# A change to a kernel

A Trainium2 kernel in raw Bass. Each change is traced through the code before it is run; then its result is given, and at the end why.

## The inputs

From the reference program:

~~~python
kernel_name = 'mk_conv_preact_d4_conv_nchw64_2818c5'
~~~

The reference program's inputs, by name, type and shape:

~~~text
x: float32 [8, 64, 96, 96]
L0_conv_W_qkv: float32 [384, 64]
L0_conv_W_out: float32 [64, 128]
L0_conv_b_out: float32 [64]
L0_conv_gamma: float32 [64]
L0_conv_beta: float32 [64]
L1_conv_W_off: float32 [128, 64, 3, 3]
L1_conv_W_conv: float32 [64, 64, 3, 3]
L1_conv_b_conv: float32 [64]
L2_conv_weight: float32 [64, 64, 3, 3]
L2_conv_bias: float32 [64]
L3_conv_weight: float32 [64, 64, 3, 3]
L3_conv_bias: float32 [64]
L3_conv_cm_weight: float32 [27, 72, 3, 3]
L3_conv_cm_bias: float32 [27]
~~~

## The kernel

This version passes the check below. Parts that the changes do not touch are left out, as marked.

~~~python
from contextlib import ExitStack
import concourse.bass as bass
from concourse import mybir
ALU = mybir.AluOpType
ACT = mybir.ActivationFunctionType
AX = mybir.AxisListType
F32 = mybir.dt.float32
I32 = mybir.dt.int32
C = 64
HW = 96
TOK = HW * HW
PAD1 = HW + 2
PAD2 = HW + 4
CHUNK = 1024
NCHUNK = TOK // CHUNK
TILES = TOK // 128
ROWS = 4
RT = HW // ROWS
RN = ROWS * HW
KK = 9
R = 2
DROWS = 8
DN = DROWS * HW
STEP_W = HW + 2 * R - 1
GROUPS = TILES // 2
STEPS = 4
GN = 256
NG = 2
META = 4 * (KK + 4 * KK)
TAB_W = HW + 3
TAB_H = HW + 2
TAB = TAB_H * TAB_W
DIRECTIONS = ((0, 1), (1, -1), (1, 0), (1, 1))
PLANE = 20 * 512
CUT = 80
PIECES = PAD2 * PAD2 // CUT
PARTS = 4
CREDIT = 8
EPS = 1e-5
G_NORM = NCHUNK
G_TAPS = (G_NORM + 1, G_NORM + 1 + 12)
G_CONV = (G_TAPS[1] + 6, G_TAPS[1] + 10)
assert G_CONV[1] + 4 == GROUPS
PLACES = {0: ((), (), (), (), (), ()),
          1: (((0, 0),), (), ((0, 1),), ((0, 2),), ((0, 3),), ((0, None),)),
          2: (((0, 0), (0, 1)), ((0, 2),), ((0, 3),), ((0, None), (1, 0), (1, 1)), ((1, 2), (1, 3)), ((1, None),))}
PART_ORDER = (2, 1, 3, 0)
DVE_SUMS = {1: (), 2: ((0, 1), (1, 1), (1, 3))}
CONV_PLACES = ((0,), (1,), (), (2,), (3,), (None,))
SUM_PLACES = ((0,), (), (), (1,), (), (), (2,), (), (3,), (), (), (None,))
FAR_BITS = 0x40000000
assert R == 2
class Chain:
    def __init__(self, engine, sem):
        self.engine, self.sem, self.count, self.before = engine, sem, 0, None
    def after(self):
        if self.before is not None:
            self.engine.wait_ge(*self.before)
            self.before = None
        return self.engine
    def own(self, instruction):
        instruction.then_inc(self.sem, 1)
        self.count += 1
        self.before = (self.sem, self.count)
        return self.before
    def named(self, instruction, sem, value):
        instruction.then_inc(sem, 1)
        self.before = (sem, value)
        return self.before
    def at(self, earlier):
        self.engine.wait_ge(*earlier)
        return self.engine
    def restart(self):
        if self.before is not None:
            self.after()
            self.engine.sem_inc(self.sem, 1)
        if self.count:
            self.engine.sem_clear(self.sem)
        self.count = 0
def build(nc, x, Wqkv, Wout, b_out, gamma, beta, Woff, Wconv, b_conv, W2, b2, W3, b3, Wcm, bcm, out):
    NB = x.shape[0]
    NP = NB // 2
    xin = x.rearrange("b c h w -> (b c) (h w)")
    xout = out.rearrange("b c h w -> (b c) (h w)")
    with ExitStack() as ctx:
        def sb(name, shape, dt=F32):
            return ctx.enter_context(nc.sbuf_tensor(name, shape, dt))
        def dram(name, shape):
            return nc.dram_tensor(name, shape, F32, kind="Internal").ap()
        def sem(name):
            s = ctx.enter_context(nc.semaphore(name))
            sems.append(s)
            return s
# ... lines 94 to 102 left out
        T = sb("work", [128, 12 * DN + (DROWS + 2 * R) * STEP_W])
        ident = sb("ident", [128, 128])
# ... lines 105 to 137 left out
        tabst = sb("tabst", [HW, 2, 2, 5, C])
        metas = sb("metas", [128, 2, META])
        G = sb("gathered_corners", [128, NG, KK, 4 * C])
        V = sb("sampled", [128, 2, KK * C])
        W = sb("weighted_corners", [128, 4, KK * C])
        VT = sb("sampled_by_channel", [128, 2, 5, GN])
        res = sb("res", [128, GN])
        ob = sb("ob", [128, GN])
        ps = ctx.enter_context(nc.psum_tensor("ps", [128, 8, 512], F32))
        setup_dma, setup_pool, setup_v, setup_pe, setup_a = map(sem, ("setup_dma", "setup_pool", "setup_v", "setup_pe", "setup_a"))
        dve_own, act_own = sem("dve_own"), sem("act_own")
        x_loaded = sem("x_loaded")
        gn_in, gn_avg, gn_var, gn_sd, gn_ready = map(sem, ("gn_in", "gn_avg", "gn_var", "gn_sd", "gn_ready"))
        staged, k_mm, k_sub, k_exp, k_norm, q_mm, q_max, q_exp, q_tr, q_cp = map(sem, (
            "staged", "k_mm", "k_sub", "k_exp", "k_norm", "q_mm", "q_max", "q_exp", "q_tr", "q_cp"))
        m_mm, m_cp, t1_mm, t1_cp, at_mm, at_cp, y_mm, y_cp = map(sem, (
            "m_mm", "m_cp", "t1_mm", "t1_cp", "at_mm", "at_cp", "y_mm", "y_cp"))
        y_scaled, x1_ready, x1_stored, xn1_ready = map(sem, ("y_scaled", "x1_ready", "x1_stored", "xn1_ready"))
        off_mm, off_read, clipped, parts_x, hats_y, hat_used, u_max, max_tr, deformed = map(sem, (
            "off_mm", "off_read", "clipped", "parts_x", "hats_y", "hat_used", "u_max", "max_tr", "deformed"))
        x1_back, conv_mm, conv_added = map(sem, ("x1_back", "conv_mm", "conv_added"))
        xn2_ready, c2_sum, c2_copied, c2_mm, c2_added = map(sem, ("xn2_ready", "c2_sum", "c2_copied", "c2_mm", "c2_added"))
        x3_stored, xn3_ready = sem("x3_stored"), sem("xn3_ready")
        n_copied, n_squared, n_tr, tab_cp, borders, cst_zeroed = map(sem, (
            "n_copied", "n_squared", "n_tr", "tab_cp", "borders", "cst_zeroed"))
        dots_loaded, norm_floor, norm_root, cos_made, cos_stored = map(sem, (
            "dots_loaded", "norm_floor", "norm_root", "cos_made", "cos_stored"))
        tab_put = (sem("tab_put0"), sem("tab_put1"))
        cos_put = (sem("cos_put0"), sem("cos_put1"))
        prods, cos_mm, cos_cp = map(sem, ("prods", "cos_mm", "cos_cp"))
        cs_loaded = (sem("cs_loaded0"), sem("cs_loaded1"))
        om_mm, om_cp, om_tr, om_tcp = map(sem, ("om_mm", "om_cp", "om_tr", "om_tcp"))
        sig_in, mask_made, meta_made, meta_put = map(sem, ("sig_in", "mask_made", "meta_made", "meta_put"))
        meta_loaded = (sem("meta_loaded0"), sem("meta_loaded1"))
        gathered = [sem(f"gathered{i}") for i in range(NG)]
        gather_may_start = sem("gather_may_start")
        weighted, transposed, vt_copied, proj_done, group_added, res_loaded, out_stored = map(sem, (
            "weighted", "transposed", "vt_copied", "proj_done", "group_added", "res_loaded", "out_stored"))
        x_flat1, x_flat2 = R1[:, 0:TOK], R2[:, 0:TOK]
        pad2_1 = R1[:, :].rearrange("p (h w) -> p h w", w=PAD2)
        pad1_2 = R2[:, :].rearrange("p (h w) -> p h w", w=PAD1)
        xs = T[:, 0:CHUNK]
        ek = T[:, CHUNK:3 * CHUNK]
        eq = T[:, 3 * CHUNK:5 * CHUNK]
# ... lines 182 to 196 left out
        M = TILES // PARTS * 2 * KK
        coordinate_slots = [R1[:, q * M:(q + 1) * M] for q in range(7)]
        meta_all = R1[:, 7 * M:7 * M + GROUPS * META]
        norm2 = T[0:PIECES, 6000 + 8 * CUT:6000 + 18 * CUT]
        def rows(v):
            return v.rearrange("p (h w) -> p h w", w=HW)
        def setup():
# ... lines 204 to 243 left out
            with nc.Block() as block:
                @block.sync
                def _(sp):
                    for dst, src in loads:
                        sp.dma_start(dst, src).then_inc(setup_dma, 16)
                    sp.wait_ge(setup_v, 1)
                    for dst, src in stores:
                        sp.dma_start(dst, src).then_inc(setup_a, 16)
                    sp.wait_ge(setup_a, 16 * len(stores))
# ... lines 253 to 255 left out
                    def band(m, size, value, width=128):
                        chain.own(chain.after().memset(m, value))
                        v = m.rearrange("p (g d) -> p g d", d=size)
                        chain.own(chain.after().affine_select(out=v, in_=v, pattern=[[-size, width // size], [0, size]],
                                                              compare_op=ALU.is_ge, fill=0.0, base=0, channel_multiplier=1))
                        chain.own(chain.after().affine_select(out=v, in_=v, pattern=[[size, width // size], [0, size]],
                                                              compare_op=ALU.is_ge, fill=0.0, base=size - 1, channel_multiplier=-1))
# ... lines 263 to 277 left out
                POOL_OPS = 4 * 3 + 6
# ... lines 279 to 357 left out
                def _(pe):
                    pe.wait_ge(setup_pool, POOL_OPS)
                    pe.wait_ge(setup_v, 2)
                    for q, (src, cols, copies) in enumerate(steps):
                        if q >= 8:
                            pe.wait_ge(setup_v, 2 + q - 7)
                        m = src.shape[1]
                        pe.matmul(ps[0:m, q % 8, 0:cols], src, ident[0:cols, 0:cols], start=True, stop=True).then_inc(setup_pe, 1)
                    pe.wait_ge(setup_v, 2 + len(steps))
                    for i in range(2):
                        mm = pe.matmul(ps[0:96, 0, 64 * i:64 * i + 64], w2rep[:, i].rearrange("p r m -> p (r m)"), ident[0:C, 0:C],
# ... lines 369 to 372 left out
                def _(sp):
                    for s in sems:
                        sp.sem_clear(s)
        def cosine_weights():
            pieces = []
            for dx in range(3):
                for i in range(2):
                    for dy in range(3):
                        pieces.append((wcs[dx * 8 + i * 4:dx * 8 + i * 4 + 4, dy, 27 * i:27 * i + 27],
                                       Wcm[:, C + 4:C + 8, dy, dx].rearrange("o c -> c o")))
                        for k in range(4):
                            r = 24 + k * 6 + dx * 2 + i
                            pieces.append((wcs[r:r + 1, dy, 27 * i:27 * i + 27],
                                           Wcm[:, C + 3 - k:C + 4 - k, dy, dx].rearrange("o c -> c o")))
            return pieces
        def program(block, p, prepare, sample):
            before = p - 1
            tiles_groups = (2, 1) if sample else (0, 0)
            scale, shift = small[:, 0:1], small[:, 1:2]
            gm = small[:, 2:4]
            var, sd = small[:, 4:5], small[:, 5:6]
            mv, tmp1 = small[:, 6:8], small[:, 8:9]
            mx, mxrow = small[:, 9:10], small[0:1, 10:11]
            c_out, c_gamma, c_beta, c_conv, c_b2, c_b3 = (chan[:, j:j + 1] for j in range(6))
            if prepare:
# ... lines 398 to 400 left out
                metap = meta_dram[bass.ds(p * 128, 128), :]
            if sample:
                x3_before = x3_dram[bass.ds(before * 128, 128), :]
                meta_before = meta_dram[bass.ds(before * 128, 128), :]
                out_before = xout[bass.ds(before * 128, 128), :]
            tabp = table.rearrange("(i h w) c -> i h w c", i=2, h=TAB_H)
            def conv_rhs(view, border, r, dy, dx, count=ROWS):
                return view[:, bass.ds(r + (border + dy), count), border + dx:border + dx + HW]
            @block.sync
            def _(sp):
                if sample:
                    def load_meta(g, slot):
                        sp.dma_start(metas[:, slot, :], meta_before[:, bass.ds(g * META, META)]).then_inc(meta_loaded[slot], 16)
                    def group(g, e, last):
                        sp.dma_start(res[:, :], x3_before[:, bass.ds(g * GN, GN)]).then_inc(res_loaded, 16)
                        if not last:
                            sp.wait_ge(weighted, g * STEPS + CREDIT)
                            load_meta(g + 1, 1 - e)
                        sp.wait_ge(group_added, g + 2)
                        sp.dma_start(out_before[:, bass.ds(g * GN, GN)], ob[:, :]).then_inc(out_stored, 16)
                    load_meta(0, 0)
                    with sp.Fori(0, GROUPS // 2 - 1) as j:
                        for e in range(2):
                            group(j * 2 + e, e, False)
                    group(GROUPS - 2, 0, False)
                    group(GROUPS - 1, 1, True)
                    sp.wait_ge(out_stored, 16 * (GROUPS + 1))
                if not prepare:
                    return
                if not sample:
                    pieces = cosine_weights()
                    with nc.allow_non_contiguous_dma(reason="a few hundred words, once"):
                        for dst, src in pieces:
                            sp.dma_start(dst, src).then_inc(res_loaded, 16)
                    sp.wait_ge(res_loaded, 16 * len(pieces))
# ... lines 436 to 484 left out
            def _(pool):
                if not sample:
                    return
                with pool.Fori(0, GROUPS // 2) as j:
                    for e in range(2):
                        idx = metas[:, e, 0:STEPS * KK].bitcast(I32)
                        pool.wait_ge(meta_loaded[e], j * 16 + 16)
                        for s in range(STEPS):
                            pool.wait_ge(weighted, j * (2 * STEPS) + (e * STEPS + s + 1 - NG + CREDIT))
                            pool.sem_inc(gather_may_start, 1)
                            for k in range(KK):
                                pool.indirect_dma_start(
# ... lines 497 to 500 left out
            def _(v):
                ch = Chain(v, dve_own)
                def group_norm(q, tiles, eps, affine=False):
                    ch.own(ch.after().bn_aggr(mv, bst[:, 0:tiles, :].rearrange("p t s -> p (t s)")))
                    ch.own(ch.after().tensor_tensor(tmp1, mv[:, 0:1], mv[:, 0:1], ALU.mult))
# ... lines 506 to 510 left out
                    ch.own(ch.after().tensor_tensor(tmp1, gm[:, 1:2], tmp1, ALU.subtract))
                    ch.named(ch.after().tensor_scalar(var, tmp1, 0.0, eps, ALU.max, ALU.add), gn_var, q + 1)
                    v.wait_ge(gn_sd, q + 1)
                    ch.own(ch.after().reciprocal(scale, sd))
# ... lines 515 to 521 left out
                def normalize_lower(out, in_, ready):
                    ch.own(ch.after().tensor_scalar(out[:, HW // 2:, :], in_[:, HW // 2:, :], scale, shift, ALU.mult, ALU.add))
                    ch.after()
                    v.nop().then_inc(ready, 1)
                def zero_border(view, border, side):
                    ch.own(ch.after().memset(view[:, 0:border, :], 0.0))
                    ch.own(ch.after().memset(view[:, side - border:side, :], 0.0))
                    ch.own(ch.after().memset(view[:, border:side - border, 0:border], 0.0))
                    ch.own(ch.after().memset(view[:, border:side - border, side - border:side], 0.0))
                def weigh(g, slot, s, sum_on_pe):
                    b = s % NG
                    v.wait_ge(gathered[b], g * (KK * 16 * STEPS // NG) + KK * 16 * (s // NG + 1))
                    Gs = G[:, b].rearrange("p k (q c) -> p (k q) c", c=C)
                    Gq = G[:, b].rearrange("p k (q c) -> p q k c", c=C)
                    w = metas[:, slot, STEPS * KK + s * 4 * KK:STEPS * KK + (s + 1) * 4 * KK] if isinstance(slot, int) else \
                        metas[:].rearrange("p e m -> p (e m)")[:, bass.ds(slot * META + (STEPS * KK + s * 4 * KK), 4 * KK)]
                    if sum_on_pe:
                        v.wait_ge(transposed, g * STEPS + (s + 2))
                        w4 = w.rearrange("p (k q) -> p q k", q=4).unsqueeze(3).to_broadcast([128, 4, KK, C])
                        ins = ch.after().tensor_tensor(W[:].rearrange("p q (k c) -> p q k c", c=C), Gq, w4, ALU.mult)
                    else:
                        ch.own(ch.after().tensor_tensor(Gs, Gs, w.unsqueeze(2).to_broadcast([128, 4 * KK, C]), ALU.mult))
                        G2 = G[:, b]
                        ch.own(ch.after().tensor_tensor(G2[:, :, 0:2 * C], G2[:, :, 0:2 * C], G2[:, :, 2 * C:4 * C], ALU.add))
                        v.wait_ge(transposed, g * STEPS + (s + 1))
                        ins = ch.after().tensor_tensor(V[:, s % 2].rearrange("p (k c) -> p k c", c=C), G2[:, :, 0:C], G2[:, :, C:2 * C], ALU.add)
                    ch.named(ins, weighted, g * STEPS + (s + 1 + CREDIT))
                def finish(g):
                    v.wait_ge(proj_done, g * 2 + 4)
                    v.wait_ge(res_loaded, g * 16 + 16)
                    v.wait_ge(out_stored, g * 16 + 16)
                    ch.named(ch.after().scalar_tensor_tensor(out=ob[:, :], in0=ps[:, 7, 0:GN], scalar=c_b3, in1=res[:, :], op0=ALU.add, op1=ALU.add),
                              group_added, g + 2)
                def steps_of(g, slot, steps, sum_on_pe=True):
                    if sample:
                        for s in steps:
                            if s is None:
                                finish(g)
                            else:
                                weigh(g, slot, s, sum_on_pe)
                for s_, count in ((y_cp, 1), (off_read, 1), (hat_used, 2), (conv_added, 3), (c2_copied, 4), (c2_added, 4),
                                  (n_tr, 2), (tab_put[0], 32), (tab_put[1], 32), (cos_mm, 2),
                                  (cos_cp, 2), (cos_put[0], 16), (cos_put[1], 16), (om_mm, 2), (om_cp, 2), (om_tr, 2),
                                  (om_tcp, 2), (weighted, CREDIT), (transposed, 2), (vt_copied, 1), (proj_done, 2),
                                  (group_added, 1), (out_stored, 16)):
                    v.sem_inc(s_, count)
                if not prepare:
                    with v.Fori(0, GROUPS) as g:
                        steps_of(g, g % 2, (0, 1, 2, 3, None), False)
                        ch.restart()
                    return
# ... lines 573 to 575 left out
                group_norm(0, 18, EPS)
                ek4 = ek.rearrange("p (i t d) -> p i t d", i=2, d=32)
                kmax, ksum = (kst[:, q, :].rearrange("p (i t) -> p i t", i=2) for q in range(2))
                wide = lambda a: a.unsqueeze(2).to_broadcast([128, 32, 32])
                def stage(c):
                    ch.named(ch.after().tensor_scalar(xs, R1[:, bass.ds(c * CHUNK, CHUNK)], scale, shift, ALU.mult, ALU.add),
                              staged, c + 1)
                def chunk(c, last):
                    slot = c % 2
                    steps_of(c, slot, (0,))
                    for i in range(2):
                        v.wait_ge(k_mm, c * 2 + (i + 1))
                        kps = ps[:, 2 * i:2 * i + 2, :].rearrange("p b n -> p (b n)").rearrange("p (t d) -> p t d", d=32)
                        ch.own(ch.after().tensor_reduce(kmax[:, i], kps, AX.X, ALU.max))
                        ch.named(ch.after().tensor_tensor(ek4[:, i], kps, wide(kmax[:, i]), ALU.subtract), k_sub, c * 2 + (i + 1))
                    steps_of(c, slot, (1,))
                    for i in range(2):
                        v.wait_ge(q_mm, c * 2 + (i + 1))
                        ch.named(ch.after().tensor_reduce(nmq[:, i:i + 1], ps[:, 2 * i:2 * i + 2, :].rearrange("p b n -> p (b n)"),
                                                          AX.X, ALU.max, negate=True), q_max, c * 2 + (i + 1))
                    for i in range(2):
                        v.wait_ge(k_exp, c * 2 + (i + 1))
                        ch.own(ch.after().tensor_reduce(ksum[:, i], ek4[:, i], AX.X, ALU.add))
                        ch.own(ch.after().reciprocal(kmax[:, i], ksum[:, i]))
                        ch.named(ch.after().tensor_tensor(ek4[:, i], ek4[:, i], wide(kmax[:, i]), ALU.mult), k_norm, c * 2 + (i + 1))
                    steps_of(c, slot, (2,))
                    v.wait_ge(q_exp, c * 2 + 2)
                    ch.own(ch.after().reciprocal(sumq[:, 2:4], sumq[:, 0:2]))
                    v.wait_ge(m_mm, c * 2 + 2)
                    for i in range(2):
                        ch.named(ch.after().scalar_tensor_tensor(out=m_bd[:, i, :], in0=ps[:, 4, 128 * i:128 * i + 128],
                                                                 scalar=sumq[:, 2 + i:3 + i], in1=head_mask[:, :], op0=ALU.mult, op1=ALU.mult),
                                  m_cp, c * 2 + (i + 1))
                    v.wait_ge(t1_mm, c + 1)
                    ch.named(ch.after().tensor_copy(t1_sb[:].rearrange("p i c -> p (i c)"), ps[:, 4, 256:384]), t1_cp, c + 1)
                    v.wait_ge(at_mm, c + 1)
                    for i in range(2):
                        q = slice(64 * i, 64 * i + 64)
                        ins = ch.after().tensor_copy(at_bd[q, q], ps[q, 4, 384:448])
                        if i == 0:
                            ch.own(ins)
                        else:
                            ch.named(ins, at_cp, c + 1)
                    steps_of(c, slot, (3,))
                    if not last:
                        v.wait_ge(y_mm, c + 1)
                        stage(c + 1)
                    v.wait_ge(y_cp, c + 2)
                    for i in range(2):
                        ch.own(ch.after().bn_stats(small[:, 16 + 6 * i:22 + 6 * i], R2[:, bass.ds(c * CHUNK + 512 * i, 512)]))
                    ch.own(ch.after().tensor_copy(bst[:].rearrange("p t s -> p (t s)")[:, bass.ds(c * 12, 12)], small[:, 16:28]))
                    steps_of(c, slot, (None,))
                    ch.restart()
                stage(0)
                ch.restart()
                with v.Fori(0, NCHUNK - 1) as c:
                    chunk(c, False)
                chunk(NCHUNK - 1, True)
                group_norm(1, 18, EPS, affine=True)
                for c in range(NCHUNK):
                    v.wait_ge(y_scaled, c + 1)
# ... lines 637 to 644 left out
                v.nop().then_inc(borders, 1)
                steps_of(G_NORM, G_NORM % 2, (0, 1, 2, 3, None), False)
                v.wait_ge(x1_stored, 16)
                v.wait_ge(xn1_ready, 2)
# ... lines 649 to 653 left out
                for e in range(2):
                    with v.Fori(0, 6) as j:
                        t = j + 6 * e
                        y0 = j * DROWS + 48 * e
                        def place(at):
                            for gi, s in PLACES[tiles_groups[e]][at]:
                                if e == 0:
                                    steps_of(j * 2 + (G_TAPS[0] + gi), (G_TAPS[0] + gi) % 2, (s,), (gi, s) not in DVE_SUMS[2])
                                else:
                                    steps_of(j + G_TAPS[1], (j + G_TAPS[1]) % 2, (s,))
                        off = ps[:, 0:4, 0:RN].rearrange("p b (n d) -> p b n d", d=2)
                        ny_b = neg_y[:, bass.ds(y0, DROWS)].unsqueeze(2).to_broadcast([128, DROWS, HW])
                        u3, v3 = rows(u_), rows(v_)
                        v.wait_ge(off_mm, t + 1)
                        two_rows = lambda a: a.rearrange("p (b r w) -> p b r w", b=4, r=2)
                        off4 = off.rearrange("p b (r w) d -> p b r w d", r=2)
                        ny4 = neg_y[:, bass.ds(y0, DROWS)].rearrange("p (b r) -> p b r", r=2).unsqueeze(3).to_broadcast([128, 4, 2, HW])
                        nx4 = neg_y[:, :].unsqueeze(1).unsqueeze(1).to_broadcast([128, 4, 2, HW])
                        ch.own(ch.after().tensor_tensor(two_rows(u_), off4[:, :, :, :, 0], ny4, ALU.max))
                        ch.named(v.tensor_tensor(two_rows(v_), off4[:, :, :, :, 1], nx4, ALU.max), off_read, t + 2)
                        ch.own(ch.after().scalar_tensor_tensor(out=u3, in0=ny_b, scalar=float(HW - 1), in1=u3, op0=ALU.add, op1=ALU.min))
                        ch.named(ch.after().scalar_tensor_tensor(out=v3, in0=nx_b, scalar=float(HW - 1), in1=v3, op0=ALU.add, op1=ALU.min),
                                 clipped, t + 1)
                        around = pad2_1[:, bass.ds(y0, DROWS + 2 * R), :]
                        ch.own(v.tensor_tensor(steps_x, around[:, :, 1:], around[:, :, :PAD2 - 1], ALU.subtract))
                        ch.named(ch.after().tensor_reduce(mx, T[:, 0:2 * DN], AX.X, ALU.max, apply_absolute_value=True), u_max, t + 1)
                        place(0)
                        v.wait_ge(max_tr, t + 1)
                        ch.own(ch.after().tensor_reduce(mxrow, ps[0:1, 4, 0:128], AX.X, ALU.max))
                        dst = pad1_2[:, bass.ds(y0 + 1, DROWS), 1:1 + HW]
                        def product(ia, q, to, earlier):
                            if ia == 0:
                                v.wait_ge(parts_x, t * 4 + PART_ORDER.index(q) + 1)
                            return ch.own(ch.at(earlier).tensor_tensor(rows(to), rows(cx[:, q]), steps_x[:, ia:ia + DROWS, q:q + HW], ALU.mult))
                        def combine(to, other, op, earlier):
                            return ch.own(ch.at(earlier).tensor_tensor(to, to, other, op))
                        b0, b1, b2, b3 = inner, prod, prod2, prod3
                        free2 = free3 = ch.before
                        product(0, 2, b0, ch.before)
                        p1 = product(0, 1, b1, free2)
                        for ia in range(2 * R + 1):
# ... lines 695 to 703 left out
                            if ia < 2 * R:
                                p1 = product(ia + 1, 1, b1, near)
                            v.wait_ge(hats_y, t * 5 + (ia + 1))
                            to = dst if ia == 0 else rows(b2)
                            free2 = free3 = ch.named(ch.at(whole).tensor_tensor(to, rows(hy[:, ia % 2]), rows(b0), ALU.mult),
                                                     hat_used, t * 5 + (ia + 1 + 2))
                            if ia > 0:
                                free3 = ch.own(ch.at(free2).tensor_tensor(dst, dst, rows(b2), ALU.add))
                            place(ia + 1)
                            b0, b2, b3 = b3, b0, b2
                        ch.after()
                        v.sem_inc(dve_own, 1)
                        far = v.value_load(mxrow.bitcast(I32))
                        with v.If(far >= FAR_BITS):
                            v.sem_clear(dve_own)
# ... lines 719 to 725 left out
                            with v.Fori(0, HW) as r:
# ... lines 727 to 731 left out
                                with v.Fori(0, HW) as s:
# ... lines 733 to 738 left out
                                    cc.restart()
                        v.nop().then_inc(deformed, 1)
                        ch.before = None
                        v.sem_clear(dve_own)
# ... lines 743 to 805 left out
                PT, PG = TILES // PARTS, GROUPS // PARTS
                slots = [a.rearrange("p (t i k) -> p t i k", t=PT, i=2) for a in coordinate_slots]
                py, px, fl, q1, q2, mk, idx = slots
                with v.Fori(0, PARTS) as h:
# ... lines 810 to 814 left out
                    for z, base, c0 in ((py, by, 0), (px, bx, 1)):
                        for i in range(2):
                            ch.own(ch.after().tensor_tensor(z[:, :, i, :], sig[:, :, i, c0:18:2], base[:, bass.ds(h * PT, PT), :], ALU.add))
                        ch.own(ch.after().tensor_scalar(z, z, -1.0, float(HW), ALU.max, ALU.min))
                    for which, z in enumerate((py, px)):
                        ch.own(ch.after().tensor_copy(q1.bitcast(I32), z))
# ... lines 821 to 824 left out
                        if which == 0:
                            ch.own(ch.after().tensor_scalar(idx, fl, float(TAB_W), float(TAB_W + 1), ALU.mult, ALU.add))
                        else:
                            ch.own(ch.after().tensor_tensor(idx, idx, fl, ALU.add))
                    ch.own(ch.after().tensor_scalar(idx[:, :, 1, :], idx[:, :, 1, :], float(TAB), None, ALU.add))
                    ch.own(ch.after().tensor_copy(meta[:, :, 0:STEPS * KK].bitcast(I32), half(idx)))
                    v.wait_ge(mask_made, h + 1)
                    wts = meta[:, :, STEPS * KK:].rearrange("p g (m c) -> p g m c", c=4)
                    ch.own(ch.after().tensor_tensor(q1, px, mk, ALU.mult))
                    ch.own(ch.after().tensor_tensor(q2, mk, q1, ALU.subtract))
# ... lines 835 to 842 left out
            def _(act):
                ch = Chain(act, act_own)
                def affine(out, in_):
                    return nc.scalar.activation(out, in_, ACT.Identity, bias=shift, scale=scale)
                def normalize_upper(out, in_, ready):
                    affine(out[:, :HW // 2, :], in_[:, :HW // 2, :]).then_inc(ready, 1)
                def root(q):
                    act.wait_ge(gn_var, q + 1)
                    nc.scalar.activation(sd, var, ACT.Sqrt).then_inc(gn_sd, 1)
                def turned(g, s):
                    t2, i = s // 2, s % 2
                    if t2 == 0:
                        act.wait_ge(proj_done, g * 2 + (i + 1))
                    act.wait_ge(transposed, g * STEPS + (s + 3))
                    nc.scalar.copy(VT[:, i, 0:4, 128 * t2:128 * t2 + 128], ps[:, 5, :].rearrange("p (k n) -> p k n", k=4))
                    nc.scalar.copy(VT[0:64, i, 4, 128 * t2:128 * t2 + 128], ps[0:64, 6, 0:128]).then_inc(vt_copied, 1)
                def steps_of(g, steps):
                    if sample:
                        for s in steps:
                            if s is not None:
                                turned(g, s)
                if not prepare:
                    with act.Fori(0, GROUPS) as g:
                        steps_of(g, range(STEPS))
                    return
                for i in range(3):
                    act.dma_start(R1[:, 3072 * i:3072 * i + 3072], xp[:, 3072 * i:3072 * i + 3072]).then_inc(x_loaded, 16)
                root(0)
                with act.Fori(0, NCHUNK) as c:
# ... lines 872 to 882 left out
                    for i in range(2):
                        act.wait_ge(q_tr, c * 2 + (i + 1))
                        nc.scalar.copy(half(eqT, i), bank2(i)).then_inc(q_cp, 1)
                    steps_of(c, (2,))
                    act.wait_ge(y_mm, c + 1)
# ... lines 888 to 900 left out
                for e in range(2):
                    with act.Fori(0, 6) as j:
                        t = j + 6 * e
                        def place(at):
                            for gi, s in PLACES[tiles_groups[e]][at]:
                                steps_of(j * 2 + (G_TAPS[0] + gi) if e == 0 else j + G_TAPS[1], (s,))
                        act.wait_ge(clipped, t + 1)
                        for n, q in enumerate(PART_ORDER):
                            end, sign = (q - R + 1, -1.0) if q >= R else (R - q, 1.0)
# ... lines 910 to 913 left out
                        for ia in range(2 * R + 1):
                            if ia >= 2:
                                place(ia - 2)
                            act.wait_ge(hat_used, t * 5 + (ia + 1))
                            ch.after()
                            ch.own(nc.scalar.activation(hy[:, ia % 2], u_, ACT.Abs, bias=taps[:, ia:ia + 1]))
# ... lines 920 to 924 left out
                act.wait_ge(x1_stored, 16)
                act.wait_ge(deformed, 12)
                act.dma_start(x_flat1, x1p).then_inc(x1_back, 16)
                with act.Fori(0, 4) as j:
# ... lines 929 to 951 left out
                def feed(t, e):
                    here = pad1_2[:, bass.ds(t * ROWS + 1, ROWS), 1:1 + HW]
                    act.wait_ge(n_tr, t + 1)
                    act.wait_ge(cos_mm, t + 1)
                    nc.scalar.copy(rows(nst[e]), here).then_inc(n_copied, 1)
                    nc.scalar.activation(rows(pr[e][:, 4]), here, ACT.Square).then_inc(n_squared, 1)
                def tabulate(t, e, puts):
                    act.wait_ge(cos_mm, t + 3)
                    act.wait_ge(cos_put[e], puts * 16 + 16)
                    nc.scalar.copy(cs[e], ps[0:10, e, 0:RN]).then_inc(cos_cp, 1)
                    act.wait_ge(n_tr, t + 3)
                    act.wait_ge(tab_put[e], puts * 32 + 32)
# ... lines 964 to 981 left out
                nc.scalar.copy(tabst[:, 0, :, 0, :], carry[:, :, :])
                nc.scalar.copy(tabst[:, 0, :, 1, :], zero[0:HW, 0:2 * C].rearrange("p (i c) -> p i c", i=2)).then_inc(tab_cp, 1)
                act.wait_ge(norm_floor, 1)
                nc.scalar.activation(norm2, norm2, ACT.Sqrt).then_inc(norm_root, 1)
                def biased(t, e):
                    act.wait_ge(om_mm, t + 3)
                    act.wait_ge(om_tr, t + 1)
                    nc.scalar.activation(omt[e], ps[0:54, e, 0:RN], ACT.Identity, bias=bcm_sb[0:54, :]).then_inc(om_cp, 1)
                def kept(t, e):
                    act.wait_ge(om_tr, t + 3)
                    nc.scalar.copy(omT[:, bass.ds(t * 3, 3), :], ps[:, 2 + e, 0:162].rearrange("p (a b) -> p a b", a=3)).then_inc(om_tcp, 1)
                def mask(h):
                    act.wait_ge(sig_in, h + 1)
                    nc.scalar.activation(mk, mk, ACT.Sigmoid).then_inc(mask_made, 1)
# ... lines 996 to 1010 left out
            def _(pe):
                def group_mean(q, matrix):
                    pe.wait_ge(gn_in, q + 1)
                    pe.matmul(ps[:, 0, 0:2], matrix, st2[:, :], start=True, stop=True).then_inc(gn_avg, 1)
                def project(i):
                    for k in range(5):
                        mm = pe.matmul(ps[64 * i:64 * i + 64, 7, 0:GN], w3[:, k, :], VT[:, i, k, :], start=k == 0, stop=k == 4,
                                       tile_position=(0, 64 * i))
                    mm.then_inc(proj_done, 1)
                def turn(g, s, sum_on_pe):
                    pe.wait_ge(weighted, g * STEPS + (s + 1 + CREDIT))
                    pe.wait_ge(vt_copied, g * STEPS + (s + 1))
                    for m in range(5):
                        out_m = ps[:, 5, 128 * m:128 * m + 128] if m < 4 else ps[0:64, 6, 0:128]
# ... lines 1025 to 1031 left out
                    if s == STEPS - 1:
                        pe.wait_ge(group_added, g + 1)
                        for i in range(2):
                            pe.wait_ge(vt_copied, g * STEPS + (s + 1 + i))
                            project(i)
                def steps_of(g, steps, sum_on_pe=True):
                    if sample:
                        for s in steps:
                            if s is not None:
                                turn(g, s, sum_on_pe)
# ... lines 1042 to 1046 left out
                with pe.Fori(0, NCHUNK) as c:
# ... lines 1048 to 1063 left out
                    for i in range(2):
                        pe.wait_ge(q_exp, c * 2 + (i + 1))
                        for q in range(8 * i, 8 * i + 8):
                            mm = pe.transpose(ps[:, q // 4, 128 * (q % 4):128 * (q % 4) + 128], eq[:, 128 * q:128 * q + 128], ident[:, :])
                        mm.then_inc(q_tr, 1)
                    for i in range(2):
# ... lines 1070 to 1077 left out
                    for i in range(2):
                        mm = pe.matmul(ps[:, 4, 256 + 64 * i:320 + 64 * i], m_bd[:, i, :], wout[:, :], start=True, stop=True)
                    mm.then_inc(t1_mm, 1)
                    pe.wait_ge(t1_cp, c + 1)
                    for i in range(2):
                        mm = pe.matmul(ps[64 * i:64 * i + 64, 4, 384:448], wv[:, :], t1_sb[:, i, :], start=True, stop=True,
                                       tile_position=(0, 64 * i))
                    mm.then_inc(at_mm, 1)
                    pe.wait_ge(at_cp, c + 1)
                    for h in range(2):
                        mm = pe.matmul(ps[:, 2 + h, :], at_bd[:, :], xs[:, 512 * h:512 * h + 512], start=True, stop=True)
                    mm.then_inc(y_mm, 1)
                    steps_of(c, (3,))
# ... lines 1091 to 1094 left out
                def offset_bank(e, j, b):
                    for k in range(KK):
                        mm = pe.matmul(ps[:, b, 0:RN], woff[:, e, k, :], conv_rhs(pad2_1, 2, j * 16 + 4 * b, k // 3 - 1, k % 3 - 1),
                                       start=k == 0, stop=k == KK - 1)
                    if b == 3:
                        mm.then_inc(off_mm, 1)
                def offset_tile(e, j, following):
                    t = j + 6 * e
                    pe.wait_ge(u_max, t + 1)
                    pe.matmul(ps[0:1, 4, 0:128], mx, ident[:, :], start=True, stop=True).then_inc(max_tr, 1)
                    for at in range(6):
                        for gi, s in PLACES[tiles_groups[e]][at]:
                            steps_of(j * 2 + (G_TAPS[0] + gi) if e == 0 else j + G_TAPS[1], (s,), (gi, s) not in DVE_SUMS[2 - e])
                        if at < 4 and following is not None:
                            if at == 0:
                                pe.wait_ge(off_read, t + 2)
                            offset_bank(*following, at)
                for b in range(4):
                    offset_bank(0, 0, b)
                    steps_of(G_NORM, ((), (0,), (1,), (2, 3))[b], False)
                for e in range(2):
                    with pe.Fori(0, 5) as j:
                        offset_tile(e, j, (e, j + 1))
                    offset_tile(e, 5, (1, 0) if e == 0 else None)
                pe.wait_ge(deformed, 12)
                pe.wait_ge(borders, 2)
                def conv(added, done, weights, g0):
                    with pe.Fori(0, 4) as j:
                        for e in range(6):
                            pe.wait_ge(added, j * 6 + (e + 1))
                            for k in range(KK):
                                mm = pe.matmul(ps[:, e % 3, 0:RN], weights[:, k, :],
                                               conv_rhs(pad1_2, 1, (j * 6 + e) * ROWS, k // 3 - 1, k % 3 - 1),
                                               start=k == 0, stop=k == KK - 1)
                            mm.then_inc(done, 1)
                            steps_of(j + g0, CONV_PLACES[e], False)
                conv(conv_added, conv_mm, wconv, G_CONV[0])
                group_mean(3, pair_avg[:, :])
                pe.wait_ge(xn2_ready, 2)
                with pe.Fori(0, 2) as j:
                    for e in range(12):
# ... lines 1136 to 1140 left out
                        mm.then_inc(c2_sum, 1)
                        steps_of(j + G_CONV[1], SUM_PLACES[e], False)
                pe.wait_ge(c2_copied, RT + 4)
                with pe.Fori(0, 2) as j:
                    for e in range(12):
                        t = j * 12 + e
                        pe.wait_ge(c2_added, t + 1)
                        pe.matmul(ps[:, e % 4, 0:RN], w2[:, :], sums[:, bass.ds(t * ROWS + 1, ROWS), :],
                                  start=True, stop=True).then_inc(c2_mm, 1)
                        steps_of(j + (G_CONV[1] + 2), SUM_PLACES[e], False)
                group_mean(4, pair_avg[:, :])
                with pe.Fori(0, RT // 2) as j:
# ... lines 1153 to 1165 left out
                def offsets_and_mask(t, e, loads):
                    pe.wait_ge(om_cp, t + 1)
                    for k in range(KK):
                        pe.matmul(ps[0:54, e, 0:RN], wcm[:, k, :], conv_rhs(pad1_2, 1, t * ROWS, k // 3 - 1, k % 3 - 1),
                                  start=k == 0, stop=False)
                    pe.wait_ge(cs_loaded[e], loads * 80 + 80)
                    for dy in range(3):
                        mm = pe.matmul(ps[0:54, e, 0:RN], wcs[:, dy, :], cst[e][:, dy:dy + ROWS, 0:HW], start=False, stop=dy == 2)
                    mm.then_inc(om_mm, 1)
                def turn_offsets(t, e):
                    pe.wait_ge(om_cp, t + 3)
                    pe.wait_ge(om_tcp, t + 1)
                    for q in range(3):
                        mm = pe.matmul(ps[:, 2 + e, 54 * q:54 * q + 54], omt[e][:, 128 * q:128 * q + 128], ident[0:54, 0:54],
                                       start=True, stop=True)
                    mm.then_inc(om_tr, 1)
# ... lines 1182 to 1190 left out
        setup()
        def stage(p, prepare, sample):
            with nc.Block() as block:
                program(block, p, prepare, sample)
            with nc.Block() as block:
                @block.sync
                def _(sp):
                    for s in sems:
                        if s not in gathered:
                            sp.sem_clear(s)
                @block.gpsimd
                def _(pool):
                    if sample:
                        for s in gathered:
                            pool.wait_ge(s, KK * 16 * STEPS // NG * GROUPS)
                        pool.dma_reset(range(gathered[0].num, gathered[-1].num + 1))
                        for s in gathered:
                            pool.sem_clear(s)
# ... lines 1209 to 1213 left out
_INS = ["x", "L0_conv_W_qkv", "L0_conv_W_out", "L0_conv_b_out", "L0_conv_gamma", "L0_conv_beta", "L1_conv_W_off",
        "L1_conv_W_conv", "L1_conv_b_conv", "L2_conv_weight", "L2_conv_bias", "L3_conv_weight", "L3_conv_bias",
        "L3_conv_cm_weight", "L3_conv_cm_bias"]
def kernel(**inputs):
# ... lines 1218 to 1223 left out
    for name in _INS:
        a = _np.ascontiguousarray(inputs[name])
        arrays[f"in_{name}_dram"] = a
        args.append(nc.dram_tensor(f"in_{name}_dram", a.shape, _mybir.dt.from_np(a.dtype), kind="ExternalInput").ap())
    out = nc.dram_tensor("out_0_dram", inputs["x"].shape, _mybir.dt.float32, kind="ExternalOutput").ap()
# ... lines 1229 to 1232 left out
~~~

## The check

Each version is built for the chip and then run in the instruction-level simulator with its race detector on. The run must end, and the outputs must be finite and agree with the reference within bounds. A version can fail by a data race, a semaphore race, a deadlock, NaN or inf, wrong values, a read of memory that it has not written, or a refusal by the build. The simulator fills memory that was never written with NaN and refuses most reads of bytes that still belong to an earlier tile.

## Change 1, to the kernel above

~~~diff
--- before.py
+++ after.py
@@ -27,6 +27,7 @@
 GN = 256
 NG = 2
 META = 4 * (KK + 4 * KK)
+WTS = STEPS * 4 * KK
 TAB_W = HW + 3
 TAB_H = HW + 2
 TAB = TAB_H * TAB_W
@@ -153,8 +154,8 @@
         m_mm, m_cp, t1_mm, t1_cp, at_mm, at_cp, y_mm, y_cp = map(sem, (
             "m_mm", "m_cp", "t1_mm", "t1_cp", "at_mm", "at_cp", "y_mm", "y_cp"))
         y_scaled, x1_ready, x1_stored, xn1_ready = map(sem, ("y_scaled", "x1_ready", "x1_stored", "xn1_ready"))
-        off_mm, off_read, clipped, parts_x, hats_y, hat_used, u_max, max_tr, deformed = map(sem, (
-            "off_mm", "off_read", "clipped", "parts_x", "hats_y", "hat_used", "u_max", "max_tr", "deformed"))
+        off_mm, off_read, clipped, parts_x, hats_y, hat_used, u_max, max_tr, max_read, deformed = map(sem, (
+            "off_mm", "off_read", "clipped", "parts_x", "hats_y", "hat_used", "u_max", "max_tr", "max_read", "deformed"))
         x1_back, conv_mm, conv_added = map(sem, ("x1_back", "conv_mm", "conv_added"))
         xn2_ready, c2_sum, c2_copied, c2_mm, c2_added = map(sem, ("xn2_ready", "c2_sum", "c2_copied", "c2_mm", "c2_added"))
         x3_stored, xn3_ready = sem("x3_stored"), sem("xn3_ready")
@@ -528,13 +529,18 @@
                     ch.own(ch.after().memset(view[:, side - border:side, :], 0.0))
                     ch.own(ch.after().memset(view[:, border:side - border, 0:border], 0.0))
                     ch.own(ch.after().memset(view[:, border:side - border, side - border:side], 0.0))
-                def weigh(g, slot, s, sum_on_pe):
+                def weigh(g, slot, s, sum_on_pe, from_psum):
                     b = s % NG
                     v.wait_ge(gathered[b], g * (KK * 16 * STEPS // NG) + KK * 16 * (s // NG + 1))
                     Gs = G[:, b].rearrange("p k (q c) -> p (k q) c", c=C)
                     Gq = G[:, b].rearrange("p k (q c) -> p q k c", c=C)
-                    w = metas[:, slot, STEPS * KK + s * 4 * KK:STEPS * KK + (s + 1) * 4 * KK] if isinstance(slot, int) else \
-                        metas[:].rearrange("p e m -> p (e m)")[:, bass.ds(slot * META + (STEPS * KK + s * 4 * KK), 4 * KK)]
+                    in_sbuf = metas[:].rearrange("p e m -> p (e m)")
+                    if from_psum:
+                        if s == 0:
+                            ch.own(ch.after().tensor_copy(ps[:, 4, 0:WTS], in_sbuf[:, bass.ds(slot * META + STEPS * KK, WTS)]))
+                        w = ps[:, 4, s * 4 * KK:(s + 1) * 4 * KK]
+                    else:
+                        w = in_sbuf[:, bass.ds(slot * META + (STEPS * KK + s * 4 * KK), 4 * KK)]
                     if sum_on_pe:
                         v.wait_ge(transposed, g * STEPS + (s + 2))
                         w4 = w.rearrange("p (k q) -> p q k", q=4).unsqueeze(3).to_broadcast([128, 4, KK, C])
@@ -552,13 +558,13 @@
                     v.wait_ge(out_stored, g * 16 + 16)
                     ch.named(ch.after().scalar_tensor_tensor(out=ob[:, :], in0=ps[:, 7, 0:GN], scalar=c_b3, in1=res[:, :], op0=ALU.add, op1=ALU.add),
                               group_added, g + 2)
-                def steps_of(g, slot, steps, sum_on_pe=True):
+                def steps_of(g, slot, steps, sum_on_pe=True, from_psum=True):
                     if sample:
                         for s in steps:
                             if s is None:
                                 finish(g)
                             else:
-                                weigh(g, slot, s, sum_on_pe)
+                                weigh(g, slot, s, sum_on_pe, from_psum)
                 for s_, count in ((y_cp, 1), (off_read, 1), (hat_used, 2), (conv_added, 3), (c2_copied, 4), (c2_added, 4),
                                   (n_tr, 2), (tab_put[0], 32), (tab_put[1], 32), (cos_mm, 2),
                                   (cos_cp, 2), (cos_put[0], 16), (cos_put[1], 16), (om_mm, 2), (om_cp, 2), (om_tr, 2),
@@ -582,13 +588,13 @@
                               staged, c + 1)
                 def chunk(c, last):
                     slot = c % 2
-                    steps_of(c, slot, (0,))
+                    steps_of(c, slot, (0,), True, False)
                     for i in range(2):
                         v.wait_ge(k_mm, c * 2 + (i + 1))
                         kps = ps[:, 2 * i:2 * i + 2, :].rearrange("p b n -> p (b n)").rearrange("p (t d) -> p t d", d=32)
                         ch.own(ch.after().tensor_reduce(kmax[:, i], kps, AX.X, ALU.max))
                         ch.named(ch.after().tensor_tensor(ek4[:, i], kps, wide(kmax[:, i]), ALU.subtract), k_sub, c * 2 + (i + 1))
-                    steps_of(c, slot, (1,))
+                    steps_of(c, slot, (1,), True, False)
                     for i in range(2):
                         v.wait_ge(q_mm, c * 2 + (i + 1))
                         ch.named(ch.after().tensor_reduce(nmq[:, i:i + 1], ps[:, 2 * i:2 * i + 2, :].rearrange("p b n -> p (b n)"),
@@ -598,7 +604,7 @@
                         ch.own(ch.after().tensor_reduce(ksum[:, i], ek4[:, i], AX.X, ALU.add))
                         ch.own(ch.after().reciprocal(kmax[:, i], ksum[:, i]))
                         ch.named(ch.after().tensor_tensor(ek4[:, i], ek4[:, i], wide(kmax[:, i]), ALU.mult), k_norm, c * 2 + (i + 1))
-                    steps_of(c, slot, (2,))
+                    steps_of(c, slot, (2,), True, False)
                     v.wait_ge(q_exp, c * 2 + 2)
                     ch.own(ch.after().reciprocal(sumq[:, 2:4], sumq[:, 0:2]))
                     v.wait_ge(m_mm, c * 2 + 2)
@@ -616,7 +622,7 @@
                             ch.own(ins)
                         else:
                             ch.named(ins, at_cp, c + 1)
-                    steps_of(c, slot, (3,))
+                    steps_of(c, slot, (3,), True, False)
                     if not last:
                         v.wait_ge(y_mm, c + 1)
                         stage(c + 1)
@@ -679,7 +685,7 @@
                         ch.named(ch.after().tensor_reduce(mx, T[:, 0:2 * DN], AX.X, ALU.max, apply_absolute_value=True), u_max, t + 1)
                         place(0)
                         v.wait_ge(max_tr, t + 1)
-                        ch.own(ch.after().tensor_reduce(mxrow, ps[0:1, 4, 0:128], AX.X, ALU.max))
+                        ch.named(ch.after().tensor_reduce(mxrow, ps[0:1, 3, 0:128], AX.X, ALU.max), max_read, t + 1)
                         dst = pad1_2[:, bass.ds(y0 + 1, DROWS), 1:1 + HW]
                         def product(ia, q, to, earlier):
                             if ia == 0:
@@ -1101,13 +1107,15 @@
                 def offset_tile(e, j, following):
                     t = j + 6 * e
                     pe.wait_ge(u_max, t + 1)
-                    pe.matmul(ps[0:1, 4, 0:128], mx, ident[:, :], start=True, stop=True).then_inc(max_tr, 1)
+                    pe.matmul(ps[0:1, 3, 0:128], mx, ident[:, :], start=True, stop=True).then_inc(max_tr, 1)
                     for at in range(6):
                         for gi, s in PLACES[tiles_groups[e]][at]:
                             steps_of(j * 2 + (G_TAPS[0] + gi) if e == 0 else j + G_TAPS[1], (s,), (gi, s) not in DVE_SUMS[2 - e])
                         if at < 4 and following is not None:
                             if at == 0:
                                 pe.wait_ge(off_read, t + 2)
+                            if at == 3:
+                                pe.wait_ge(max_read, t + 1)
                             offset_bank(*following, at)
                 for b in range(4):
                     offset_bank(0, 0, b)
~~~

### Trace

1. Hunks in order.
- `WTS = STEPS * 4 * KK` = 4·36 = 144, a constant.
- A new semaphore `max_read` joins the `map(sem, ...)` list.
- `weigh` gains `from_psum`. At `s == 0` it copies 144 fp32 words from `metas` into `ps[:, 4, 0:144]`, and every step then takes `w` from bank 4. Otherwise `w` comes from `metas` through `bass.ds`.
- `steps_of` on the Vector engine gains `from_psum=True` and passes it on.
- The four weighing calls in `chunk` pass `True, False`.
- The Vector reduction of the maximum reads bank 3 instead of 4 and signals `max_read` instead of `dve_own`.
- The PE transpose of `mx` writes bank 3, and PE waits for `max_read` before offset bank 3 of the next tile.

2. Offsets and legality. `META` = 4·(9+36) = 180, so flattened `metas` holds 360 words. Slot 0 copies words 36..179 and slot 1 words 216..359, which is in bounds. Step `s` reads bank columns 36s..36s+35, and step 3 ends at 143. This is the same layout as the old `STEPS * KK + s * 4 * KK`. The copy is fp32 to fp32, 576 bytes of a 2 KiB bank. The Trainium skill on PSUM allows VectorE writes of 4-byte types and at most one tensor input from PSUM. Both products take `Gq` or `Gs` from SBUF and only `w` from PSUM, which is legal. The views `p q k` with a broadcast of 64 have the same dimensions as before.

3. Does the copy read weights that have arrived? It stands after `v.wait_ge(gathered[b], ...)`. Pool issues those gathers only after `pool.wait_ge(meta_loaded[e], j * 16 + 16)`, so the load precedes the copy. Can a later load overwrite the slot under it? Group g+1's load goes to slot 1−e after `weighted >= g*4 + 8`. With 8 credits this means that all four steps of group g−1 are done, and group g−1's copy was awaited before its first product. Slot reuse is ordered.

4. Copy before reads. `ch.own(ch.after().tensor_copy(...))` sets `before`, and the product uses `ch.after()`, so step 0 waits for the copy. Steps 1 to 3 are later on the same queue, after that wait. The Trainium skill on the vector engine says the drain alone does not make a read after write safe; here a semaphore wait stands between.

5. Could a new copy overwrite bank 4 under an old product? In the taps loop, `ch.at(earlier)` followed by `ch.own` can replace a product in `before` by a later Vector instruction, for which the next `ch.after()` then waits. A wait that settles it is in `finish`: `v.wait_ge(proj_done, g * 2 + 4)`. PE projects group g only after `turn` has waited for `weighted` of its step 3. For e=0 the order is (0,0),(0,1) / (0,2) / (0,3) / (0,None),(1,0),(1,1): the copy for gi=1 comes after `finish` of gi=0. (1,None) at place 5 precedes the next trip's (0,0). For e=1, (0,None) at place 5 precedes the next (0,0). In the no-prepare loop, `None` ends every group. All closed by `finish`.

6. Who else writes bank 4 between a group's steps? `m_mm`, `t1_mm` and `at_mm` write columns 0..447 in the chunk loop, and there `from_psum` is False for groups 0..8. Group 9 (`G_NORM`) starts after the last chunk, whose `at_mm` was awaited and whose bank was read by Vector before. PE's following work uses bank 0 (`group_mean`) and banks 0..3 (`offset_bank`). `turn` writes 5 and 6, `project` 7. `conv` uses `e % 3`, and the last convolution `e % 4`. The banks of `c2_sum` are left out; its four credits do not name them. Groups end at 35, in the `c2_mm` loop, so the later table code runs with no weighing. Vector and PE do not meet in bank 4 in the printed lines; ACT reads 5 and 6 there.

7. Bank 3, before the matmul: can PE overwrite offsets still being read? The matmul waits for `u_max >= t + 1`. On Vector, the op after the `off_read` read waits for it through `ch.after()`. The first offset read counts in `dve_own`, and the reduction that signals `u_max` waits for a higher `dve_own` count. Both reads of banks 0:4 are over before `u_max`. For t=0, t=5 and t=11 alike this holds. The offset accumulation in bank 3 ended with `stop` before `off_mm`, so `start=True` clears no open group.

8. Bank 3, after the matmul: can the next tile's offsets overwrite the maximum? At `at == 3`, `pe.wait_ge(max_read, t + 1)` precedes `offset_bank`. Trip t=0 waits for 1, t=4 for 5, t=5 (following (1, 0)) for 6, t=10 for 11. Tile 11 has no following, and the next PE work waits for `deformed` 12. Vector's collisions with banks 0..2 do not occur, since of banks 0..3 it reads bank 3 only, after its offset reads.

9. Does the new wait close a cycle? Vector's reduction needs `place(0)` and `max_tr`. PE issues `max_tr`'s matmul before its place 0 steps, and Vector's `place(0)` needs only PE's turns at 0 and earlier. PE's places 1..3 need Vector's places 1..3, which come after the reduction. PE reaches `at == 3` with the reduction already issued. No cycle.

10. `max_read` in the chain. `free2 = free3 = ch.before` is now `(max_read, t + 1)`. `product(0, 2, ...)` and `product(0, 1, ...)` wait on it, and a pair with an expression is what `named` gives elsewhere. The count starts at 0, rises by one per tile, and is cleared with `sems` in the next Block. `dve_own` loses one increment for the reduction and gains one per copy; both are counted by `own` itself, so its literals follow. At the end of a tile place 5 holds only `None`, so no copy is left pending at `v.sem_clear(dve_own)`. Semaphores total about 95, against the 256 on the core, of which some are reserved.

11. `weigh` with a plain integer slot (`G_NORM % 2`, `(NCHUNK-1) % 2`) now goes through `bass.ds` of an int, as `load_meta(0, 0)` does with `bass.ds(g * META, META)`. Calls in omitted lines take the default `from_psum=True`; their text is not visible.

12. Forecast: no fault is met. The riskiest access is the `mx` matmul into bank 3, held before by `u_max` and after by `pe.wait_ge(max_read, t + 1)`; bank 4's reuse is held by `proj_done` in `finish`. What remains is the unseen bank of `c2_sum`. A pass is expected.

Verdict before the run: it passes the check (chance of passing: 89 in 100).

### Result

The version passed the check. It also gave the right result on a Trainium2 chip.

## Why change 1 passed

A near version failed with a data race:

~~~text
PsumBankConflict: PSUM bank conflict (core 0): DVE READ(ps) and the earlier Activation READ(ps) both use PSUM bank 6, partitions 0-31, and nothing orders them: the earlier instruction is Activation instruction #605 and engine DVE is only synchronized with Activation instructions through #603.
Prior Instruction I-8763 : ACT TensorCopy out=[dt.float32@sampled_by_channel_set+1024:[[2560, 64], [1, 128]]] in=[dt.float32@ps_set+3072:[[4096, 64], [1, 128]]]  update:S[vt_copied]++1
[cut]
~~~

From that version to this one (the hunks that bear on the fault; 12 others are left out):

~~~diff
--- before.py
+++ after.py
@@ -532,12 +530,16 @@
                     ch.own(ch.after().memset(view[:, border:side - border, 0:border], 0.0))
                     ch.own(ch.after().memset(view[:, border:side - border, side - border:side], 0.0))
-                def weigh(g, slot, s, sum_on_pe):
+                def weigh(g, slot, s, sum_on_pe, from_psum):
                     b = s % NG
                     v.wait_ge(gathered[b], g * (KK * 16 * STEPS // NG) + KK * 16 * (s // NG + 1))
                     Gs = G[:, b].rearrange("p k (q c) -> p (k q) c", c=C)
                     Gq = G[:, b].rearrange("p k (q c) -> p q k c", c=C)
-                    if s == 0:
-                        v.wait_ge(weights_in_psum, g + 1)
-                    w = ps[:, 6, bass.ds(slot * WTS + (128 + s * 4 * KK), 4 * KK)]
+                    in_sbuf = metas[:].rearrange("p e m -> p (e m)")
+                    if from_psum:
+                        if s == 0:
+                            ch.own(ch.after().tensor_copy(ps[:, 4, 0:WTS], in_sbuf[:, bass.ds(slot * META + STEPS * KK, WTS)]))
+                        w = ps[:, 4, s * 4 * KK:(s + 1) * 4 * KK]
+                    else:
+                        w = in_sbuf[:, bass.ds(slot * META + (STEPS * KK + s * 4 * KK), 4 * KK)]
                     if sum_on_pe:
                         v.wait_ge(transposed, g * STEPS + (s + 2))
@@ -861,12 +863,4 @@
                     nc.scalar.copy(VT[:, i, 0:4, 128 * t2:128 * t2 + 128], ps[:, 5, :].rearrange("p (k n) -> p k n", k=4))
                     nc.scalar.copy(VT[0:64, i, 4, 128 * t2:128 * t2 + 128], ps[0:64, 6, 0:128]).then_inc(vt_copied, 1)
-                    if s == 1:
-                        weights(g + 1)
-                def weights(g):
-                    act.wait_ge(meta_here, g + 1)
-                    nc.scalar.copy(ps[:, 6, bass.ds(g % 2 * WTS + 128, WTS)],
-                                   metas[:].rearrange("p e m -> p (e m)")[:, bass.ds(g % 2 * META + STEPS * KK, WTS)]).then_inc(weights_in_psum, 1)
-                if sample:
-                    weights(0)
                 def steps_of(g, steps):
                     if sample:
~~~

The rule is the skill's PSUM page: two different engines must not touch one bank and quadrant at the same time, reads against reads included. So the easiest break is whichever bank holds the weights. `tensor_copy(ps[:, 4, 0:WTS], ...)` makes Vector both the writer and the reader of bank 4. The transposed maximum moves to `ps[0:1, 3, 0:128]`, and the four calls in `chunk` pass `False` because PE writes bank 4 there. In the printed loops that take the weights from bank 4, no other engine uses that bank.

The near version put the weights in bank 6, whose columns 0 to 127 ACT drains with `ps[0:64, 6, 0:128]`. Its message names that pair: a DVE read against the Activation TensorCopy that increments `vt_copied`. Vector does not wait for `vt_copied`. For product s on the PE-sum path it waits until turn s−1 is done. That turn had waited only for copies through step s−2, so copy s−1 may still be reading bank 6. `weights_in_psum` was awaited only at `s == 0` and covers ACT only up to the weights copy. The move to bank 4 removes that meeting.

Bank 3 is held by `u_max` before the `mx` matmul and by `pe.wait_ge(max_read, t + 1)` before the next offsets.

The trace in hindsight. Step 6 decided it, with "Vector and PE do not meet in bank 4 in the printed lines; ACT reads 5 and 6 there"; steps 7 and 8 close the moved bank 3. Step 9 is false at "PE reaches `at == 3` with the reduction already issued": without `sample`, `PLACES[0]` is empty, so nothing but the new `max_read` wait holds PE there. Step 8 is false at "the next PE work waits for `deformed` 12": tile 11's place steps run first, though `turn` and `project` avoid bank 3 in the printed lines. Neither changes the conclusion. Step 6 left the `c2_sum` bank open in omitted lines; the run reported no conflict there.

To carry over. When an operand is moved into PSUM, list every engine that touches that bank and quadrant while it lives there, readers included, and find the wait between each pair; different columns of one bank do not separate them.
